# A change to a kernel

A Trainium2 kernel in raw Bass. Each change is traced through the code before it is run; then its result is given, and at the end why.

## The inputs

From the reference program:

~~~python
kernel_name = 'mk_prb_d2_jaxref_r8_0b889a'
~~~

The reference program's inputs, by name, type and shape:

~~~text
L0_attn_x: float32 [4, 512, 256]
L0_attn_Wz: float32 [256, 256]
L0_attn_bz: float32 [256]
L0_attn_Wn: float32 [256, 256]
L0_attn_bn: float32 [256]
L0_ffn_router_w: float32 [8, 256]
L0_ffn_gate_w: float32 [8, 256, 176]
L0_ffn_up_w: float32 [8, 256, 176]
L0_ffn_down_w: float32 [8, 176, 256]
L0_ffn_s_gate_w: float32 [256, 352]
L0_ffn_s_gate_b: float32 [352]
L0_ffn_s_up_w: float32 [256, 352]
L0_ffn_s_up_b: float32 [352]
L0_ffn_s_down_w: float32 [352, 256]
L0_ffn_s_down_b: float32 [256]
L1_attn_W_DKV_w: float32 [64, 256]
L1_attn_W_DKV_b: float32 [64]
L1_attn_W_UK_w: float32 [2048, 64]
L1_attn_W_UK_b: float32 [2048]
L1_attn_W_UV_w: float32 [2048, 64]
L1_attn_W_UV_b: float32 [2048]
L1_attn_W_KR_w: float32 [64, 128]
L1_attn_W_KR_b: float32 [64]
L1_attn_W_DQ_w: float32 [192, 256]
L1_attn_W_DQ_b: float32 [192]
L1_attn_W_UQ_w: float32 [2048, 192]
L1_attn_W_UQ_b: float32 [2048]
L1_attn_W_QR_w: float32 [64, 128]
L1_attn_W_QR_b: float32 [64]
L1_attn_W_O_w: float32 [256, 2048]
L1_attn_W_O_b: float32 [256]
L1_ffn_w_router: float32 [8, 256]
L1_ffn_wg: float32 [8, 640, 256]
L1_ffn_wu: float32 [8, 640, 256]
L1_ffn_wd: float32 [8, 256, 640]
L1_ffn_sg: float32 [2, 640, 256]
L1_ffn_su: float32 [2, 640, 256]
L1_ffn_sd: float32 [2, 256, 640]
~~~

## The kernel

This version passes the check below. Parts that the changes do not touch are left out, as marked.

~~~python
from contextlib import ExitStack
import concourse.bass as bass
from concourse import mybir
F32 = mybir.dt.float32
F32R = mybir.dt.float32r
I32 = mybir.dt.int32
U32 = mybir.dt.uint32
ALU = mybir.AluOpType
ACT = mybir.ActivationFunctionType
AX = mybir.AxisListType
P = 128
BATCH, SEQ, DIM = 4, 512, 256
TOKENS = BATCH * SEQ
NT = TOKENS // P
TPC = SEQ // P
KD = DIM // P
E = 8
TOPK = 2
MAX_TILES = (TOPK * TOKENS + E * (P - 1)) // P
SLOTS = MAX_TILES * P
EPS = 1e-5
PAIRS = NT // 2
# ... lines 23 to 28 left out
NSH = 2
def split_passes(a, b):
    return [(a[0], b[0]), (a[1], b[0]), (a[0], b[1])]
class Ctx:
    kept, phase = [], []
    def __init__(self, nc, stack):
        self.nc, self.stack = nc, stack
    def sb(self, name, shape, dt=F32):
        t = self.stack.enter_context(self.nc.sbuf_tensor(name, shape, dt))
        return t
    def sem(self, name):
        keep = name.startswith(("out_stored", "scattered", "gathered", "weights_in"))
        s = self.nc.alloc_semaphore(name=name)
        (self.kept if keep else self.phase).append(s)
        return s
def chain(engine, sem):
    count = [0]
    def link(ins):
        count[0] += 1
        ins.then_inc(sem, 1)
        engine.wait_ge(sem, count[0])
    return link
# ... lines 51 to 128 left out
def norm_route_scalar(act, G, n, ps, softmax):
# ... lines 130 to 135 left out
    if softmax:
        act.wait_ge(n.rmax_ready, 1)
        act.activation(n.rexp[:, :, :], n.probs[:, :, :], ACT.Exp).then_inc(n.score_ready, 1)
    else:
        act.wait_ge(n.rmax_ready, 1)
        act.activation(n.rexp[:, :, :], n.probs[:, :, :], ACT.Exp, scale=-1.0).then_inc(n.score_ready, 1)
def norm_route_vector(dve, G, n, ps, x, x_landed, softmax):
# ... lines 143 to 147 left out
    for t in range(NT):
        if x_landed is not None and t % TPC == 0:
            dve.wait_ge(x_landed[t // TPC], 16)
        dve.bn_stats(n.stats[:, t, :], x[:, t, :]).then_inc(n.stat_done, 1)
# ... lines 152 to 172 left out
    def each(a):
        return a.unsqueeze(2).to_broadcast(wide)
    if softmax:
# ... lines 176 to 182 left out
        link(dve.tensor_tensor(n.probs[:, :, :], n.rexp[:, :, :], each(n.rmax[:, :]), ALU.mult))
    else:
        dve.wait_ge(n.logits_done, 1)
        dve.tensor_scalar(n.probs[:, :, :], ps[:, 4, 0:P].rearrange("p (t e) -> p t e", e=E), -88.0, None, ALU.max
# ... lines 187 to 234 left out
def scatter_gpsimd(pool, G, n, sorted_x):
    for r in range(TOPK):
        pool.wait_ge(n.slots_ready, r + 1)
        for t in range(NT):
            pool.wait_ge(n.xn_ready, t + 1)
            pool.indirect_dma_start(sorted_x[:, :], bass.IndirectOffsetOnAxis(ap=G.slot[:, r, t:t + 1], axis=0),
                                    n.xn[:, t, :], None).then_inc(n.scattered, 16)
class Routed:
    def __init__(self, c, L, hidden, rows, banks):
        self.L, self.I, self.rows, self.n = L, hidden, rows, hidden // rows
# ... lines 245 to 269 left out
    def step(t, load):
        if load:
            row = sp.snap(P * t + P)
            sp.wait_ge(R.x_tr, t + 1)
            sp.dma_start(R.xg[:, :], sorted_x[bass.ds(row, P), :]).then_inc(R.x_in, 16)
        row = sp.snap(P * t - P)
        sp.wait_ge(R.y_up, t)
        sp.dma_start(sorted_y[bass.ds(row, P), :], R.y[:, :]).then_inc(R.y_stored, 16)
# ... lines 278 to 284 left out
def rtensor(pe, G, R, W, ps, eid_ready, weights_landed):
    wide, down0 = 2 * R.I, KD * 2 * R.I
    def x_transposes(value):
        pe.wait_ge(R.x_in, 16 * value)
        for k in range(KD):
            last = pe.transpose(ps[:, 4, k * P:(k + 1) * P], R.xg[:, k * P:(k + 1) * P], G.ident[:, :])
        last.then_inc(R.x_tr, 1)
    def gate_up(t, value):
        e = pe.value_load(G.eid[0:1, bass.ds(t, 1)], min_val=0, max_val=E - 1)
        at = pe.snap(e * R.stride)
        if weights_landed is not None:
            ready = pe.snap(16 * e + 16)
            pe.wait_ge(weights_landed, ready)
# ... lines 298 to 304 left out
    def down(t, value, before):
        e = pe.value_load(G.eid[0:1, bass.ds(t, 1)], min_val=0, max_val=E - 1)
        at = pe.snap(e * R.stride)
        pe.wait_ge(R.h_up, value)
        if before is not None:
            pe.wait_ge(R.y_up, before)
        for c in range(R.n):
            last = pe.matmul(ps[:, 7, 0:DIM], R.hT[:, c * P:(c + 1) * P],
                             W[0:R.rows, bass.ds(at + (down0 + c * DIM), DIM)], start=(c == 0), stop=(c == R.n - 1))
        last.then_inc(R.dn_done, 1)
    def h_transposes(value):
        pe.wait_ge(R.h_done, value)
        for c in range(R.n):
            last = pe.transpose(ps[0:R.rows, 5 + c // 4, (c % 4) * P:(c % 4) * P + P],
                                R.h[:, c * R.rows:(c + 1) * R.rows], G.ident[:, :])
        last.then_inc(R.h_tr, 1)
# ... lines 321 to 338 left out
def rscalar(act, R, ps):
    gw = R.banks // 2 if R.banks > 1 else 1
    def x_up(value):
        act.wait_ge(R.x_tr, value)
        act.activation(R.xT[:, :], ps[:, 4, 0:DIM], ACT.Copy).then_inc(R.x_up, 1)
    def silu(value):
        act.wait_ge(R.gu_done, value)
        src = ps[:, 0, 0:R.I] if R.banks == 1 else ps[:, 0:gw, 0:R.width]
        dst = R.silu[:, :] if R.banks == 1 else R.silu[:, :].rearrange("p (b w) -> p b w", b=gw)
        act.activation(dst, src, ACT.Silu).then_inc(R.silu_done, 1)
    def y_up(value, stored):
        act.wait_ge(R.dn_done, value)
        if stored is not None:
            act.wait_ge(R.y_stored, stored)
        act.activation(R.y[:, :], ps[:, 7, 0:DIM], ACT.Copy).then_inc(R.y_up, 1)
# ... lines 354 to 366 left out
def rvector(dve, R, ps):
    gw = R.banks // 2 if R.banks > 1 else 1
    def h(value):
        dve.wait_ge(R.silu_done, value)
        up = ps[:, 0, R.I:2 * R.I] if R.banks == 1 else ps[:, gw:2 * gw, 0:R.width]
        dst, s = (R.h[:, :], R.silu[:, :]) if R.banks == 1 else (
            R.h[:, :].rearrange("p (b w) -> p b w", b=gw), R.silu[:, :].rearrange("p (b w) -> p b w", b=gw))
        dve.tensor_tensor(dst, up, s, ALU.mult).then_inc(R.h_done, 1)
    def h_up(value):
        dve.wait_ge(R.h_tr, value)
        n = min(R.n, 4)
        if R.n > 4:
            dve.tensor_copy(R.hT[:, 4 * P:R.n * P], ps[0:R.rows, 6, 0:(R.n - 4) * P])
        dve.tensor_copy(R.hT[:, 0:n * P], ps[0:R.rows, 5, 0:n * P]).then_inc(R.h_up, 1)
# ... lines 381 to 385 left out
def gather_gpsimd(pool, G, R, sorted_y, first, second, gathered):
    pool.wait_ge(R.y_stored, 16 * MAX_TILES)
    for t in range(NT):
        for r, dst in enumerate((first, second)):
            pool.indirect_dma_start(dst[:, t, :], None, sorted_y[:, :],
                                    bass.IndirectOffsetOnAxis(ap=G.slot[:, r, t:t + 1], axis=0)
                                    ).then_inc(gathered[t // TPC], 16)
def combine_vector(dve, G, acc, first, second, gathered, summed):
    for t in range(NT):
        dve.wait_ge(gathered[t // TPC], 16 * TOPK * TPC)
        dve.scalar_tensor_tensor(out=acc[:, t, :], in0=first[:, t, :], scalar=G.weight[:, 0, t:t + 1],
                                 in1=acc[:, t, :], op0=ALU.mult, op1=ALU.add).then_inc(summed, 1)
        dve.wait_ge(summed, 2 * t + 1)
        dve.scalar_tensor_tensor(out=acc[:, t, :], in0=second[:, t, :], scalar=G.weight[:, 1, t:t + 1],
                                 in1=acc[:, t, :], op0=ALU.mult, op1=ALU.add).then_inc(summed, 1)
class LoopChain:
    def __init__(self, engine, sem, i, per):
        self.engine, self.sem, self.i, self.per, self.k = engine, sem, i, per, 0
    def __call__(self, ins):
        self.k += 1
        ins.then_inc(self.sem, 1)
        self.engine.wait_ge(self.sem, self.per * self.i + self.k)
    def close(self):
        assert self.k == self.per
def split_gpsimd(pool, raw, hi, lo, landed, steps, count):
    if landed is not None:
        pool.wait_ge(landed, 16)
    pool.tensor_copy(hi, raw).then_inc(steps, 1)
    pool.wait_ge(steps, count + 1)
    pool.tensor_tensor(lo, raw, hi, ALU.subtract).then_inc(steps, 1)
    return count + 2
# ... lines 417 to 455 left out
def layer0(nc, G, ps, A, sorted_x, sorted_y, x_dram):
    with ExitStack() as stack:
        c = Ctx(nc, stack)
        n = NormRoute(c, 0)
        R = Routed(c, 0, I0, C0, 1)
        x = c.sb("x", [P, NT, DIM])
        W = c.sb("experts0", [P, E * R.stride])
# ... lines 463 to 484 left out
        GATE, UP = [6, 4, 6], [7, 5, 7]
# ... lines 486 to 488 left out
        CHUNK = TPC * DIM
# ... lines 490 to 508 left out
            def _(pool):
                k = split_gpsimd(pool, gw[:, :, :], gw_hi[:, :, :], gw_lo[:, :, :], gw_in, wsplit, 0)
                k = split_gpsimd(pool, su[:, :, :], su_hi[:, :, :], su_lo[:, :, :], su_in, wsplit, k)
                k = split_gpsimd(pool, sd[:, :, :], sd_hi[:, :, :], sd_lo[:, :, :], sd_in, wsplit, k)
                k = split_gpsimd(pool, db[:, :], db_hi[:, :], db_lo[:, :], db_in, wsplit, k)
                pool.wait_ge(zeroed, 16)
                scatter_gpsimd(pool, G, n, sorted_x)
                gather_gpsimd(pool, G, R, sorted_y, n.xn, x, gathered)
# ... lines 517 to 578 left out
                    def silu(ci):
                        rows = S0[ci]
                        act.wait_ge(gate_done, 3 * i + (ci + 1))
                        act.activation(hf[0:rows, ci, :], ps[0:rows, GATE[ci], :], ACT.Silu,
                                       bias=sb[0:rows, ci:ci + 1]).then_inc(silu_done, 1)
                    def round_h(ci):
                        rows = S0[ci]
                        act.wait_ge(hf_done, 3 * i + (ci + 1))
                        act.activation(hs_hi[0:rows, ci, :], hf[0:rows, ci, :], ACT.Copy).then_inc(hhi_done, 1)
# ... lines 588 to 605 left out
                    def gru(e):
                        dve.wait_ge(gates_done, 6 * i + (5 + e))
                        link(dve.scalar_tensor_tensor(out=s[:, e, :], in0=ps[:, KD + e, :], scalar=gb05[:, e:e + 1],
                                                      in1=s[:, e, :], op0=ALU.add, op1=ALU.max))
                        link(dve.tensor_tensor(z[:, e, :], z[:, e, :], s[:, e, :], ALU.mult))
                        dve.tensor_tensor_scan(h[:, e, :], keep[:, e, :], z[:, e, :], 0.5, ALU.mult,
                                               ALU.add).then_inc(gru_h, 1)
                    def shared(ci):
                        rows = S0[ci]
                        dve.wait_ge(up_done, 3 * i + (ci + 1))
                        dve.wait_ge(silu_done, 3 * i + (ci + 1))
                        dve.scalar_tensor_tensor(out=hf[0:rows, ci, :], in0=ps[0:rows, UP[ci], :],
                                                 scalar=sb[0:rows, 3 + ci:4 + ci], in1=hf[0:rows, ci, :],
                                                 op0=ALU.add, op1=ALU.mult).then_inc(hf_done, 1)
                    def rest(ci):
                        rows = S0[ci]
                        dve.wait_ge(hhi_done, 3 * i + (ci + 1))
                        dve.tensor_tensor(hs_lo[0:rows, ci, :], hf[0:rows, ci, :], hs_hi[0:rows, ci, :],
                                          ALU.subtract).then_inc(hs_split, 1)
# ... lines 625 to 642 left out
def layer1_shared(nc, G, ps, A, sorted_x):
    with ExitStack() as stack:
        c = Ctx(nc, stack)
        n = NormRoute(c, 1)
        NC = I1 // C1
# ... lines 648 to 659 left out
            def _(sp):
                sp.dma_start(n.rw[:, :, :], A["L1_router"]).then_inc(n.rw_landed, 16)
                sp.dma_start(raw[:, :], A["s1"][:, 0, :]).then_inc(raw_in, 16)
                sp.wait_ge(wsplit, 2)
                sp.dma_start(raw[:, :], A["s1"][:, 1, :]).then_inc(raw_in, 16)
            @block.gpsimd
            def _(pool):
                split_gpsimd(pool, raw[:, :], w_hi[:, :], w_lo[:, :], raw_in, wsplit, 0)
                scatter_gpsimd(pool, G, n, sorted_x)
                pool.wait_ge(n.scattered, 16 * TOPK * NT)
            def down(pe, i, ci):
                if ci == 0:
                    pe.wait_ge(acc_free, i + 1)
                pe.wait_ge(hs_split, NC * i + (ci + 1))
                for t in range(TPC):
                    h2 = [a[:, ci, t * P:(t + 1) * P] for a in (hs_hi, hs_lo)]
                    w2 = [w[:, down0 + ci * DIM:down0 + (ci + 1) * DIM] for w in (w_hi, w_lo)]
                    for q, (a, b) in enumerate(split_passes(h2, w2)):
                        last = pe.matmul(ps[:, 4 + t, 0:DIM], a, b, start=(ci == 0 and q == 0),
                                         stop=(ci == NC - 1 and q == 2))
                return last
# ... lines 681 to 713 left out
                        def silu(ci):
                            act.wait_ge(gate_done, NC * i + (ci + 1))
                            if ci >= 2:
                                act.wait_ge(hs_split, NC * i + (ci - 1))
                            act.activation(hf[:, ci % 2, :], ps[:, 2 * (ci % 2), :], ACT.Silu).then_inc(silu_done, 1)
                        def round_h(ci):
                            act.wait_ge(hf_done, NC * i + (ci + 3))
                            act.activation(hs_hi[:, ci, :], hf[:, ci % 2, :], ACT.Copy).then_inc(hhi_done, 1)
# ... lines 722 to 741 left out
                        def product(ci):
                            dve.wait_ge(up_done, NC * i + (ci + 1))
                            dve.wait_ge(silu_done, NC * i + (ci + 1))
                            dve.tensor_tensor(hf[:, ci % 2, :], ps[:, 2 * (ci % 2) + 1, :], hf[:, ci % 2, :], ALU.mult
                                              ).then_inc(hf_done, 1)
                        def rest(ci):
                            dve.wait_ge(hhi_done, NC * i + (ci + 1))
                            dve.tensor_tensor(hs_lo[:, ci, :], hf[:, ci % 2, :], hs_hi[:, ci, :], ALU.subtract
                                              ).then_inc(hs_split, 1)
# ... lines 751 to 758 left out
def layer1_routed(nc, G, ps, A, sorted_x, sorted_y, W):
    with ExitStack() as stack:
        c = Ctx(nc, stack)
        R = Routed(c, 1, I1, C1, 4)
# ... lines 763 to 765 left out
            def _(sp):
                rsync(sp, R, sorted_x, sorted_y, (ready, 1))
            @block.gpsimd
            def _(pool):
                pool.sem_inc(ready, 1)
                for e in range(E):
                    pool.dma_start(W[:, e * R.stride:(e + 1) * R.stride],
                                   A["e1"][:, e * R.stride:(e + 1) * R.stride]).then_inc(weights_in, 16)
                    pool.wait_ge(weights_in, 16 * (e + 1))
            @block.tensor
            def _(pe):
                rtensor(pe, G, R, W, ps, ready, weights_in)
            @block.scalar
            def _(act):
                rscalar(act, R, ps)
            @block.vector
            def _(dve):
                rvector(dve, R, ps)
HEADS, HD = 16, 128
QC, KVC = 192, 64
QR = [96, 97]
HP = HEADS // 2
HALF = 2
SCALE = float(HD) ** -0.5
def attention(nc, G, ps, A, sorted_y, out_dram, stored):
    with ExitStack() as stack:
# ... lines 792 to 794 left out
        M = c.sb("M", [P, HP, DIM])
# ... lines 796 to 819 left out
def absorb(nc, c, G, ps, A, N_hi, N_lo, U_hi, U_lo, M, obias, onesrow, dq_hi, dq_lo, dk_hi, dk_lo, dq_b, dk_b,
# ... lines 821 to 824 left out
    GH = 4
    with nc.Block() as block:
        @block.sync
        def _(sp):
            sp.dma_start(uq[:, :, :], A["uq"]).then_inc(q_in, 16)
            sp.dma_start(uk[:, :, :], A["uk"]).then_inc(k_in, 16)
            sp.dma_start(uv[:, :, :], A["uv"]).then_inc(v_in, 16)
            sp.dma_start(wo[:, :, :], A["wo"]).then_inc(o_in, 16)
            sp.dma_start(dq[:, :, :], A["dq"]).then_inc(d_in, 16)
            sp.dma_start(dk[:, :, :], A["dk"]).then_inc(d_in, 16)
            sp.dma_start(dq_b[:, :], A["dq_b"]).then_inc(b_in, 16)
            sp.dma_start(dk_b[:, :], A["dk_b"]).then_inc(b_in, 16)
            sp.dma_start(uv_b[:, :], A["uv_b"]).then_inc(b_in, 16)
            sp.dma_start(o_b[:, :], A["o_b"]).then_inc(b_in, 16)
            sp.wait_ge(b_in, 64)
        @block.gpsimd
        def _(pool):
            pool.memset(onesrow[:, :], 1.0)
            pool.wait_ge(d_in, 32)
            pool.tensor_copy(dq_hi[:, :, :], dq[:, :, :]).then_inc(dhi, 1)
            pool.tensor_copy(dk_hi[:, :, :], dk[:, :, :]).then_inc(dhi, 1)
            pool.wait_ge(dhi, 2)
            pool.tensor_tensor(dq_lo[:, :, :], dq[:, :, :], dq_hi[:, :, :], ALU.subtract).then_inc(dsplit, 1)
            pool.tensor_tensor(dk_lo[:, :, :], dk[:, :, :], dk_hi[:, :, :], ALU.subtract).then_inc(dsplit, 1)
            pool.wait_ge(dsplit, 2)
        @block.tensor
        def _(pe):
# ... lines 852 to 861 left out
            pe.wait_ge(v_in, 32)
            for p in range(HP):
                if p >= 2:
                    pe.wait_ge(m_up, 2 * (p - 1))
# ... lines 866 to 876 left out
        def _(act):
            for g in range(HEADS // GH):
                for ch in range(2):
                    act.wait_ge(n_mm, 2 * g + ch + 1)
                    src = ps[0:QR[ch], 2 * (g % 2) + ch, 0:GH * (KVC + 1)].rearrange("p (h c) -> p h c", h=GH)
                    dst = N_hi[0:QR[ch], ch, :].rearrange("p (h c) -> p h c", c=KVC)[:, GH * g:GH * (g + 1), :]
                    act.activation(dst, src[:, :, 0:KVC], ACT.Copy).then_inc(n_hi, 1)
                    act.activation(U_hi[0:QR[ch], ch, GH * g:GH * (g + 1)], src[:, :, KVC], ACT.Copy).then_inc(n_hi, 1)
        @block.vector
        def _(dve):
            for g in range(HEADS // GH):
                for ch in range(2):
# ... lines 889 to 894 left out
                    dve.tensor_tensor(lo, src[:, :, 0:KVC], hi, ALU.subtract).then_inc(n_lo, 1)
            for p in range(HP):
                dve.wait_ge(m_mm, p + 1)
                for r in range(2):
# ... lines 899 to 912 left out
        def span(b):
            return slice(b * SEQ, (b + 1) * SEQ)
# ... lines 915 to 964 left out
                        act.wait_ge(cq_mm, 2 * b + 2)
                        for m in range(2):
                            act.activation(cq[0][0:QR[0], m, span(b)], ps[0:QR[0], bank + m, :], ACT.Identity,
                                           bias=dq_b[:, m:m + 1]).then_inc(cq_hi, 1)
                    if b >= 1:
                        a, bank = b - 1, 4 * ((b - 1) % 2)
                        act.wait_ge(tr_mm, 2 * a + 1)
                        act.activation(vall[:, 0, a * TPC:(a + 1) * TPC, :],
                                       ps[:, bank + 3, :].rearrange("p (t c) -> p t c", t=TPC)[:, :, 0:KVC], ACT.Copy
                                       ).then_inc(vall_hi, 1)
            @block.vector
            def _(dve):
                for b in range(BATCH + 1):
                    if b < BATCH:
                        bank = 4 * (b % 2)
                        dve.wait_ge(ckv_hi, b + 1)
                        dve.scalar_tensor_tensor(out=ckv[1][:, span(b)], in0=ps[:, bank + 2, :], scalar=dk_b[:, 0:1],
                                                 in1=ckv[0][:, span(b)], op0=ALU.add, op1=ALU.subtract
                                                 ).then_inc(ckv_lo, 1)
                        for m in range(2):
                            dve.wait_ge(cq_hi, 2 * b + (m + 1))
                            dve.scalar_tensor_tensor(out=cq[1][0:QR[0], m, span(b)], in0=ps[0:QR[0], bank + m, :],
                                                     scalar=dq_b[:, m:m + 1], in1=cq[0][0:QR[0], m, span(b)],
                                                     op0=ALU.add, op1=ALU.subtract).then_inc(cq_lo, 1)
                    if b >= 1:
                        a, bank = b - 1, 4 * ((b - 1) % 2)
                        dve.wait_ge(tr_mm, 2 * a + 2)
                        dve.tensor_copy(vall[:, 1, a * TPC:(a + 1) * TPC, :],
                                        ps[:, bank + 2, :].rearrange("p (t c) -> p t c", t=TPC)[:, :, 0:KVC]
                                        ).then_inc(vall_lo, 1)
                        dve.wait_ge(qb_mm, b)
                        dve.tensor_copy(qb[:, a * TPC:(a + 1) * TPC, :],
                                        ps[:, bank, 0:TPC * HEADS].rearrange("p (t h) -> p t h", t=TPC)
                                        ).then_inc(qb_up, 1)
            @block.gpsimd
            def _(pool):
                for i, (part, value) in enumerate(((v1[:, :, KVC:P], 1.0), (v0[:, :, KVC:P], 0.0))):
                    pool.memset(part.bitcast(F32), value).then_inc(ones_set, 1)
                    pool.wait_ge(ones_set, i + 1)
                pool.wait_ge(ob_up, 1)
                for b in range(BATCH):
                    pool.wait_ge(cq_mm, 2 * b + 2)
                    for part in range(2):
                        pool.memset(cq[part][QR[0]:QR[1], 1, span(b)].bitcast(F32), 1.0 - part).then_inc(ones_set, 1)
                        pool.wait_ge(ones_set, 2 * b + (part + 3))
                    tiles = G.acc[:, b * TPC:(b + 1) * TPC, :]
                    pool.tensor_tensor(tiles, tiles, obias_all[:, :].unsqueeze(1).to_broadcast([P, TPC, DIM]), ALU.add
                                       ).then_inc(ob_add, 1)
                    pool.wait_ge(ob_add, b + 1)
def attend(nc, c, G, ps, sorted_y, out_dram, stored, N, M, cq, ckv, vall, v1, v0, qb):
    ckc = [c.sb(f"ckc_{s}", [P, SEQ], F32R) for s in ("hi", "lo")]
    qs = c.sb("qs", [P, 4, SEQ], F32R)
    mx, full, shift = c.sb("mx", [P, TPC]), c.sb("full", [P, TPC]), c.sb("shift", [P, 2, TPC])
    diag = c.sb("diag", [P, 2, TPC, P], F32R)
    pf = c.sb("pf", [P, 2, HALF * SEQ])
    p_hi, p_lo = c.sb("p_hi", [P, 2, HALF * SEQ], F32R), c.sb("p_lo", [P, 2, HALF * SEQ], F32R)
    num, den = c.sb("num", [P, 2, SEQ]), c.sb("den", [P, 2, SEQ])
    O = c.sb("O", [P, HP, SEQ])
    index, wfix = c.sb("index", [P, TOPK, TPC], U32), c.sb("wfix", [P, TOPK, TPC])
    rows = c.sb("rows", [P, TOPK, TPC, DIM])
    (ckc_hi, ckc_lo, v1_up, v0_up, qp_mm, q_hi, q_lo, mx_mm, mx_done, full_done, shift_done, diag_done, st_mm,
     exps, lo_a, lo_b, pv_mm, drained, inverted, normed, op_mm, oadd, fixed, gathered, summed) = (
         c.sem(f"{s}_at") for s in (
             "ckc_hi", "ckc_lo", "v1_up", "v0_up", "qp_mm", "q_hi", "q_lo", "mx_mm", "mx_done", "full_done",
             "shift_done", "diag_done", "st_mm", "exps", "lo_a", "lo_b", "pv_mm", "drained", "inverted", "normed",
             "op_mm", "oadd", "fixed", "gathered", "summed"))
    QB, PVB = 6, 7
    LEAD = 4
    HC = SEQ // 2
    ROUTED = TOPK * TPC
    def heads(b, h):
        return HEADS * b + h
    def sequences(engine, step, tail):
        for s in range(LEAD):
            step(0, s, False)
        with engine.Fori(0, BATCH - 1) as b:
            for s in range(LEAD, HEADS + LEAD):
                step(b, s, False)
        for s in range(LEAD, HEADS + 1):
            step(BATCH - 1, s, True)
        tail(BATCH - 1)
    def begins(b):
        return isinstance(b, int) and b == 0
    def normalised(s):
        return ((s - 3) // 2, 0) if s % 2 else ((s - 4) // 2, 1)
    def nothing(b):
        pass
    with nc.Block() as block:
        @block.sync
        def _(sp):
            for b in range(BATCH):
                sp.wait_ge(oadd, 2 * b + 2)
                sp.dma_start(out_dram.rearrange("(t p) d -> p t d", p=P)[:, b * TPC:(b + 1) * TPC, :],
                             G.acc[:, b * TPC:(b + 1) * TPC, :]).then_inc(stored, 16)
            sp.wait_ge(stored, 16 * BATCH)
        @block.gpsimd
        def _(pool):
            def make_diag(b, h):
                pool.wait_ge(shift_done, heads(b, h + 1))
                pool.tensor_tensor(diag[:, h % 2, :, :], G.ident[:, :].unsqueeze(1).to_broadcast([P, TPC, P]),
                                   shift[:, h % 2, :].unsqueeze(2).to_broadcast([P, TPC, P]), ALU.mult
                                   ).then_inc(diag_done, 1)
            def normalise(b, s):
                p, half = normalised(s)
                pool.wait_ge(inverted, 2 * HP * b + (2 * p + half + 1))
                cols = slice(half * HC, (half + 1) * HC)
                pool.tensor_tensor(O[:, p % HP, cols], num[:, p % 2, cols], den[:, p % 2, cols], ALU.mult
                                   ).then_inc(normed, 1)
            def step(b, s, last):
                k = s % HEADS
                if k == 0 and s < HEADS or s == HEADS and not last:
                    here = b + s // HEADS
                    if s == HEADS:
                        pool.wait_ge(summed, ROUTED * b + ROUTED)
                    pool.tensor_copy(index[:, :, :], G.slot[:, :, bass.ds(TPC * here, TPC)]).then_inc(fixed, 1)
                    pool.tensor_copy(wfix[:, :, :], G.weight[:, :, bass.ds(TPC * here, TPC)]).then_inc(fixed, 1)
                    pool.wait_ge(fixed, 2 * here + 2)
                if not (last and s + 1 >= HEADS):
                    make_diag(b, s + 1)
                if k < ROUTED and not (last and s >= HEADS):
                    r, j = k % TOPK, k // TOPK
                    pool.indirect_dma_start(rows[:, r, j, :], None, sorted_y[:, :],
                                            bass.IndirectOffsetOnAxis(ap=index[:, r, j:j + 1], axis=0)
                                            ).then_inc(gathered, 16)
                if s == HEADS + 3:
                    pool.wait_ge(op_mm, 2 * b + 1)
                if s >= 3:
                    normalise(b, s)
                if not (last and s >= HEADS):
                    pool.wait_ge(exps, 4 * HEADS * b + (4 * s + 4))
                    for i in range(2):
                        cols = slice(i * SEQ, (i + 1) * SEQ)
                        pool.tensor_tensor(p_lo[:, 1, cols], pf[:, 1, cols], p_hi[:, 1, cols], ALU.subtract
                                           ).then_inc(lo_b, 1)
                if s == HEADS + 3:
                    pool.wait_ge(op_mm, 2 * b + 2)
            def tail(b):
                normalise(b, HEADS + 1)
                normalise(b, HEADS + 2)
            make_diag(0, 0)
            sequences(pool, step, tail)
        @block.tensor
        def _(pe):
            def q_proj(b, p, first=False):
                if not first:
                    pe.wait_ge(q_lo, heads(b, 2 * p))
                    if p == HP + 3:
                        pe.wait_ge(oadd, 2 * b + 2)
                here = b + p // HP
                for ch in range(2):
                    at = 2 * (p % HP) * KVC
                    n2 = [w[0:QR[ch], ch, at:at + 2 * KVC] for w in N]
                    c2 = [w[0:QR[ch], ch, bass.ds(SEQ * here, SEQ)] for w in cq]
                    for q, (u, v) in enumerate(split_passes(n2, c2)):
                        done = pe.matmul(ps[:, QB, :], u, v, start=(ch == 0 and q == 0), stop=(ch == 1 and q == 2))
                done.then_inc(qp_mm, 1)
            def maxima(b, h, half, first=False):
                if half == 0:
                    pe.wait_ge(q_lo, heads(b, h + 1))
                if not first:
                    pe.wait_ge(mx_done, 2 * HEADS * b + (2 * h + half))
                for i in range(2):
                    t = 2 * half + i
                    done = pe.matmul(ps[:, i, :], qs[:, h % 4, t * P:(t + 1) * P],
                                     ckv[0][:, bass.ds(SEQ * (b + h // HEADS), SEQ)], start=True, stop=True)
                done.then_inc(mx_mm, 1)
            def scores(b, h, half, first=False):
                if half == 0:
                    pe.wait_ge(diag_done, heads(b, h + 1))
                    if h % HEADS == 0:
                        pe.wait_ge(ckc_hi, b + (h // HEADS + 1))
                        pe.wait_ge(ckc_lo, b + (h // HEADS + 1))
                if not first:
                    pe.wait_ge(exps, 4 * HEADS * b + (4 * (h - 1) + 2 * half + 2))
                for i in range(HALF):
                    t, out = HALF * half + i, ps[:, 2 + 2 * half + i, :]
                    pe.matmul(out, ckc[0][:, t * P:(t + 1) * P], qs[:, h % 4, :], start=True, stop=False)
                    pe.matmul(out, ckc[1][:, t * P:(t + 1) * P], qs[:, h % 4, :], start=False, stop=False)
                    done = pe.matmul(out, G.ones[:, :], diag[:, h % 2, :, :].rearrange("p t c -> p (t c)"),
                                     start=False, stop=True)
                done.then_inc(st_mm, 1)
            def values(b, h, half, first=False):
                if half == 0:
                    if not first:
                        pe.wait_ge(drained, 2 * HEADS * b + 2 * h)
                    if h % HEADS == 0:
                        pe.wait_ge(v1_up, b + (h // HEADS + 1))
                        pe.wait_ge(v0_up, b + (h // HEADS + 1))
                    pe.wait_ge(lo_a, heads(b, h + 1))
                for i in range(HALF):
                    if half == 1:
                        pe.wait_ge(lo_b, 2 * HEADS * b + (2 * h + i + 1))
                    t, cols = HALF * half + i, slice(i * SEQ, (i + 1) * SEQ)
                    for q, (u, v) in enumerate(((v1, p_hi), (v1, p_lo), (v0, p_hi))):
                        done = pe.matmul(ps[:, PVB, :], u[:, t, :], v[:, half, cols],
                                         start=(t == 0 and q == 0), stop=(t == TPC - 1 and q == 2))
                if half == 1:
                    done.then_inc(pv_mm, 1)
            def output(b, half, last=False):
                pe.wait_ge(normed, 2 * HP * b + (2 * (HP - 1) + half + 1))
                pe.wait_ge(q_lo, heads(b, HEADS) if last else heads(b, HEADS + 4))
                if half == 1:
                    pe.wait_ge(oadd, 2 * b + 1)
                for i in range(2):
                    t = 2 * half + i
                    for p in range(HP):
                        done = pe.matmul(ps[:, QB, i * DIM:(i + 1) * DIM], O[:, p, t * P:(t + 1) * P], M[:, p, :],
                                         start=(p == 0), stop=(p == HP - 1))
                done.then_inc(op_mm, 1)
            def step(b, s, last):
                here, more, first = not (last and s >= HEADS), not (last and s + 1 >= HEADS), begins(b) and s == 0
                if more:
                    maxima(b, s + 1, 0)
                if not first:
                    values(b, s - 1, 0, begins(b) and s == 1)
                if here:
                    scores(b, s, 0, first)
                if more:
                    maxima(b, s + 1, 1)
                if not first:
                    values(b, s - 1, 1)
                if s == HEADS + 3:
                    output(b, 1)
                if here:
                    scores(b, s, 1, first)
                if s == HEADS + 2:
                    output(b, 0)
                if s % 2 == 1 and not (last and (s + 3) // 2 >= HP):
                    q_proj(b, (s + 3) // 2)
            def tail(b):
                output(b, 0, True)
                output(b, 1, True)
            q_proj(0, 0, True)
            q_proj(0, 1)
            maxima(0, 0, 0, True)
            maxima(0, 0, 1)
            sequences(pe, step, tail)
        @block.scalar
        def _(act):
            def q_up(b, p):
                act.wait_ge(qp_mm, HP * b + (p + 1))
                for r in range(2):
                    act.activation(qs[0:KVC, (2 * p + r) % 4, :], ps[r * KVC:(r + 1) * KVC, QB, :],
                                   ACT.Copy).then_inc(q_hi, 1)
            def fix_keys(here):
                act.activation(ckc[0][:, :], ckv[0][:, bass.ds(SEQ * here, SEQ)].bitcast(F32), ACT.Copy
                               ).then_inc(ckc_hi, 1)
            def fix_values(here):
                act.activation(v1[:, :, 0:KVC], vall[:, 0, bass.ds(TPC * here, TPC), :].bitcast(F32), ACT.Copy
                               ).then_inc(v1_up, 1)
            def exponentials(b, s, half):
                src = ps[:, 2 + 2 * half:4 + 2 * half, :].rearrange("p b c -> p (b c)")
                if not (begins(b) and s == 0):
                    if half == 0:
                        act.wait_ge(lo_a, heads(b, s))
                    else:
                        act.wait_ge(lo_b, 2 * HEADS * b + 2 * s)
                act.activation(pf[:, half, :], src, ACT.Exp, scale=SCALE).then_inc(exps, 1)
                act.activation(p_hi[:, half, :], src, ACT.Exp, scale=SCALE).then_inc(exps, 1)
            def drain(b, h):
                p, at = h // 2, (h % 2) * KVC
                act.wait_ge(pv_mm, heads(b, h + 1))
                if h % 2 == 0 and not (begins(b) and p < 2):
                    act.wait_ge(normed, 2 * HP * b + 2 * (p - 1))
                act.activation(num[at:at + KVC, p % 2, :], ps[0:KVC, PVB, :], ACT.Copy).then_inc(drained, 1)
                act.activation(den[at:at + KVC, p % 2, :], ps[KVC:P, PVB, :], ACT.Copy).then_inc(drained, 1)
            def step(b, s, last):
                here = not (last and s >= HEADS)
                if here:
                    act.wait_ge(st_mm, 2 * HEADS * b + (2 * s + 1))
                    exponentials(b, s, 0)
                if not (begins(b) and s == 0):
                    drain(b, s - 1)
                if s == HEADS and not last:
                    fix_values(b + 1)
                if here:
                    act.wait_ge(st_mm, 2 * HEADS * b + (2 * s + 2))
                    if s == HEADS - 1 and not last:
                        fix_keys(b + 1)
                    exponentials(b, s, 1)
                if s % 2 == 1 and not (last and (s + 3) // 2 >= HP):
                    q_up(b, (s + 3) // 2)
            q_up(0, 0)
            q_up(0, 1)
            fix_keys(0)
            fix_values(0)
            sequences(act, step, nothing)
        @block.vector
        def _(dve):
            def q_rest(b, p):
                for r in range(2):
                    h = 2 * p + r
                    dve.wait_ge(q_hi, heads(b, h + 1))
                    dve.tensor_tensor(qs[KVC:P, h % 4, :], ps[r * KVC:(r + 1) * KVC, QB, :],
                                      qs[0:KVC, h % 4, :], ALU.subtract).then_inc(q_lo, 1)
            def fix_keys(here):
                dve.tensor_copy(ckc[1][:, :], ckv[1][:, bass.ds(SEQ * here, SEQ)]).then_inc(ckc_lo, 1)
            def fix_values(here):
                dve.tensor_copy(v0[:, :, 0:KVC], vall[:, 1, bass.ds(TPC * here, TPC), :]).then_inc(v0_up, 1)
            def row_max(b, h, half):
                dve.wait_ge(mx_mm, 2 * HEADS * b + (2 * h + half + 1))
                dve.tensor_reduce(mx[:, 2 * half:2 * half + 2], ps[:, 0:2, :], AX.X, ALU.max).then_inc(mx_done, 1)
            def row_shift(b, h):
                bias = qb[:, bass.ds(TPC * (b + h // HEADS), TPC), h % HEADS]
                dve.wait_ge(mx_done, 2 * HEADS * b + (2 * h + 2))
                dve.tensor_tensor(full[:, :], mx[:, :], bias, ALU.add).then_inc(full_done, 1)
                dve.wait_ge(full_done, heads(b, h + 1))
                dve.tensor_tensor(shift[:, h % 2, :], bias, full[:, :], ALU.subtract).then_inc(shift_done, 1)
            def invert(b, s):
                p, half = normalised(s)
                dve.wait_ge(drained, 2 * HEADS * b + 4 * (p + 1))
                part = den[:, p % 2, half * HC:(half + 1) * HC]
                dve.reciprocal(part, part).then_inc(inverted, 1)
            def add_output(b, half):
                dve.wait_ge(op_mm, 2 * b + (half + 1))
                dve.wait_ge(summed, ROUTED * b + ROUTED)
                tiles = G.acc[:, bass.ds(TPC * b + 2 * half, 2), :].rearrange("p t d -> p (t d)")
                dve.tensor_tensor(tiles, ps[:, QB, :], tiles, ALU.add).then_inc(oadd, 1)
            def add_routed(b, k):
                r, j = k % TOPK, k // TOPK
                tile = G.acc[:, bass.ds(TPC * b + j, 1), :].rearrange("p a d -> p (a d)")
                dve.wait_ge(gathered, 16 * ROUTED * b + 16 * ROUTED)
                if r > 0:
                    dve.wait_ge(summed, ROUTED * b + k)
                dve.scalar_tensor_tensor(out=tile, in0=rows[:, r, j, :], scalar=wfix[:, r, j:j + 1], in1=tile,
                                         op0=ALU.mult, op1=ALU.add).then_inc(summed, 1)
            def step(b, s, last):
                here, more = not (last and s >= HEADS), not (last and s + 1 >= HEADS)
                if more:
                    row_max(b, s + 1, 0)
                if s == HEADS + 3:
                    add_output(b, 0)
                if s >= 3:
                    invert(b, s)
                if more:
                    row_max(b, s + 1, 1)
                    row_shift(b, s + 1)
                if s == HEADS and not last:
                    dve.wait_ge(pv_mm, heads(b, HEADS))
                    fix_values(b + 1)
                if here:
                    dve.wait_ge(exps, 4 * HEADS * b + (4 * s + 2))
                    dve.tensor_tensor(p_lo[:, 0, :], pf[:, 0, :], p_hi[:, 0, :], ALU.subtract).then_inc(lo_a, 1)
                if s == HEADS - 1 and not last:
                    dve.wait_ge(st_mm, 2 * HEADS * b + 2 * HEADS)
                    fix_keys(b + 1)
                if s == HEADS + 3:
                    add_output(b, 1)
                if s % 2 == 1 and not (last and (s + 3) // 2 >= HP):
                    q_rest(b, (s + 3) // 2)
                if ROUTED <= s < 2 * ROUTED:
                    add_routed(b, s - ROUTED)
            def tail(b):
                invert(b, HEADS + 1)
                invert(b, HEADS + 2)
                add_output(b, 0)
                add_output(b, 1)
            q_rest(0, 0)
            q_rest(0, 1)
            fix_keys(0)
            fix_values(0)
            row_max(0, 0, 0)
            row_max(0, 0, 1)
            row_shift(0, 0)
            sequences(dve, step, tail)
def program(nc, A, x_dram, out_dram):
    sorted_x = nc.dram_tensor("sorted_x", (SLOTS, DIM), F32, kind="Internal").ap()
    sorted_y = nc.dram_tensor("sorted_y", (SLOTS, DIM), F32, kind="Internal").ap()
    class G:
        pass
    with ExitStack() as stack:
        Ctx.kept, Ctx.phase = [], []
        c = Ctx(nc, stack)
        ps = stack.enter_context(nc.psum_tensor("ps", [P, 8, 512], F32))
        stored = c.sem("out_stored")
        G.acc = c.sb("acc", [P, NT, DIM])
        G.xT_hi = c.sb("xT_hi", [P, KD, TOKENS], F32R)
        G.xT_lo = c.sb("xT_lo", [P, KD, TOKENS], F32R)
        make_constants(nc, c, G)
        layer0(nc, G, ps, A, sorted_x, sorted_y, x_dram)
        layer1_shared(nc, G, ps, A, sorted_x)
        stride1 = KD * 2 * I1 + (I1 // C1) * DIM
        with nc.sbuf_tensor("experts1", [P, E * stride1], F32) as W:
            layer1_routed(nc, G, ps, A, sorted_x, sorted_y, W)
        nc.clear_and_free_semaphores(Ctx.phase)
        nc.all_engine_barrier()
        attention(nc, G, ps, A, sorted_y, out_dram, stored)
def kernel(**inputs):
    import numpy as np
    import concourse.bacc as bacc
    from concourse.bass_utils import run_bass_kernel_spmd
    a = {k: np.asarray(v) for k, v in inputs.items()}
    def rows(w, p=P):
        return w.reshape(-1, p, w.shape[-1]).transpose(1, 0, 2)
    def cols(v):
        out = np.zeros((-(-v.size // P), P), v.dtype)
        out.reshape(-1)[:v.size] = v
        return out.T
    def padded(w):
        out = np.zeros((-(-w.shape[0] // P) * P, w.shape[1]), w.dtype)
        out[:w.shape[0]] = w
        return rows(out)
    def experts(gate, up, down, p):
        gu = np.concatenate([gate, up], 2)
        ne = gu.shape[0]
        gu = gu.reshape(ne, KD, P, -1).transpose(2, 0, 1, 3).reshape(P, ne, -1)
        d = down.reshape(ne, -1, p, DIM).transpose(2, 0, 1, 3).reshape(p, ne, -1)
        dp = np.zeros((P,) + d.shape[1:], d.dtype)
        dp[:p] = d
        return np.concatenate([gu, dp], 2).reshape(P, -1)
    host = {
        "L0_router": rows(a["L0_ffn_router_w"].T),
        "gru_w": rows(np.concatenate([a["L0_attn_Wz"].T, a["L0_attn_Wn"].T], 1)),
        "gru_b": np.concatenate([cols(a["L0_attn_bz"]), cols(a["L0_attn_bn"])], 1),
        "s0_gu": rows(np.concatenate([a["L0_ffn_s_gate_w"], a["L0_ffn_s_up_w"]], 1)),
        "s0_d": padded(a["L0_ffn_s_down_w"]),
        "s0_b": np.concatenate([cols(a["L0_ffn_s_gate_b"]), cols(a["L0_ffn_s_up_b"])], 1),
        "s0_db": a["L0_ffn_s_down_b"].reshape(1, DIM),
        "e0": experts(a["L0_ffn_gate_w"], a["L0_ffn_up_w"], a["L0_ffn_down_w"], C0),
    }
    bias_column = lambda w, b, n: np.concatenate([w.reshape(HEADS, HD, n), b.reshape(HEADS, HD, 1)], 2)
    host.update({
        "L1_router": rows(a["L1_ffn_w_router"].T),
        "s1": experts(a["L1_ffn_sg"].transpose(0, 2, 1), a["L1_ffn_su"].transpose(0, 2, 1),
                      a["L1_ffn_sd"].transpose(0, 2, 1), C1).reshape(P, NSH, -1),
        "e1": experts(a["L1_ffn_wg"].transpose(0, 2, 1), a["L1_ffn_wu"].transpose(0, 2, 1),
                      a["L1_ffn_wd"].transpose(0, 2, 1), C1),
        "uq": bias_column(a["L1_attn_W_UQ_w"], a["L1_attn_W_UQ_b"], QC).transpose(1, 0, 2),
        "uk": bias_column(a["L1_attn_W_UK_w"], a["L1_attn_W_UK_b"], KVC).transpose(1, 0, 2),
        "uv": a["L1_attn_W_UV_w"].reshape(HEADS, HD, KVC).transpose(1, 0, 2),
        "wo": a["L1_attn_W_O_w"].reshape(DIM, HEADS, HD).transpose(2, 1, 0),
        "dq": rows(a["L1_attn_W_DQ_w"].T),
        "dk": rows(np.concatenate([a["L1_attn_W_DKV_w"].T] * 2, 1)),
        "dq_b": a["L1_attn_W_DQ_b"].reshape(2, QR[0]).T,
        "dk_b": np.concatenate([a["L1_attn_W_DKV_b"]] * 2).reshape(P, 1),
        "uv_b": a["L1_attn_W_UV_b"].reshape(HEADS, HD).T,
        "o_b": a["L1_attn_W_O_b"].reshape(1, DIM),
    })
    host = {k: np.ascontiguousarray(v) for k, v in host.items()}
    x = np.ascontiguousarray(a["L0_attn_x"]).reshape(TOKENS, DIM)
    nc = bacc.Bacc("TRN2", target_bir_lowering=False, num_devices=1)
    A = {k: nc.dram_tensor(f"in_{k}", v.shape, F32, kind="ExternalInput").ap() for k, v in host.items()}
    x_dram = nc.dram_tensor("in_x", x.shape, F32, kind="ExternalInput").ap()
    out_dram = nc.dram_tensor("out", (TOKENS, DIM), F32, kind="ExternalOutput").ap()
    program(nc, A, x_dram, out_dram)
    arrays = {f"in_{k}": v for k, v in host.items()}
    arrays["in_x"] = x
    r = run_bass_kernel_spmd(nc, [arrays], core_ids=[0])
    return r.results[0]["out"].reshape(BATCH, SEQ, DIM)
~~~

## The check

Each version is built for the chip and then run in the instruction-level simulator with its race detector on. The run must end, and the outputs must be finite and agree with the reference within bounds. A version can fail by a data race, a semaphore race, a deadlock, NaN or inf, wrong values, a read of memory that it has not written, or a refusal by the build. The simulator fills memory that was never written with NaN and refuses most reads of bytes that still belong to an earlier tile. The race detector takes semaphore waits and drains, with what follows from them, as order. Queue order serves between TensorE's matmuls and transposes, except in the row-tile case below; on another engine it does not order a compute instruction's write after an earlier compute instruction's read, whatever the distance. It also counts as data races, when nothing orders them, two engines on one PSUM bank and 32-partition quadrant, reads included; two matmuls from different row tiles of one tiling mode into one bank and quadrant; and two Pool instructions in which different Q7 cores both read or both write the same 16 partitions, the cores being counted from each operand's start partition. A wait on an engine's compute instruction covers its earlier compute instructions. Most reads of SBUF or PSUM bytes last written under another tensor's name are refused, padding included.

## Change 1, to the kernel above

~~~diff
--- before.py
+++ after.py
@@ -1294,6 +1294,8 @@
                     row_max(b, s + 1, 0)
                 if s == HEADS + 3:
                     add_output(b, 0)
+                if s % 2 == 0 and s > 0 and not (last and (s + 2) // 2 >= HP):
+                    q_rest(b, (s + 2) // 2)
                 if s >= 3:
                     invert(b, s)
                 if more:
@@ -1310,8 +1312,6 @@
                     fix_keys(b + 1)
                 if s == HEADS + 3:
                     add_output(b, 1)
-                if s % 2 == 1 and not (last and (s + 3) // 2 >= HP):
-                    q_rest(b, (s + 3) // 2)
                 if ROUTED <= s < 2 * ROUTED:
                     add_routed(b, s - ROUTED)
             def tail(b):
~~~

### Trace

1. Hunks, in order.
   - Hunk 1, vector `step`: adds `q_rest(b, (s + 2) // 2)` on even s > 0, after `row_max(b, s + 1, 0)` and `add_output(b, 0)`, before `invert`. It touches `qs`, PSUM bank `QB` = 6, `q_hi` and `q_lo`.
   - Hunk 2: removes `q_rest(b, (s + 3) // 2)` from the end of odd steps, after `add_output(b, 1)`. Same objects.

2. Are all pairs still produced once?
   - Before: s=1 gives p=2, s=3 gives p=3, loop s=5..19 gives p=4..11, and the last batch s=5..11 gives p=4..7.
   - After: s=2 gives p=2, loop s=4..18 gives p=3..10, and the last batch s=4..12 gives p=3..7.
   - Pair 11 of batch b is now pair 3 of batch b+1 at s=4. Its wait is `heads(b, h + 1)`: 16(b+1)+7 = 16b+23, the value that pair 11 used. Counts agree, and `q_lo` ends at the same total.

3. Does the later `q_rest` close a cycle?
   - At even s, `row_max(b, s + 1, 0)` needs `maxima(b, s + 1, 0)`, which waits for `q_lo` at 16b+s+2. Pair s/2 ran at step s-2 and supplies exactly that. At s=2 the value is 4, from the prologue.
   - At odd s+1, head s+2 lies in pair (s+2)/2, done in step s.
   - `q_proj(b, p)` at PE step s-1 waits `q_lo` for 2p = s+2, again from step s-2.
   - ACT's `q_up` at step s-1 comes after exponentials and a drain, which need DVE work of step s-1 at most.
   - No cycle appears.

4. Is `qs` still safe? Pair p at step s writes heads s+2 and s+3, in the slots of s-2 and s-1. `q_rest` waits `q_hi`, which follows `qp_mm`, and the PE issues that `q_proj` after `scores(b, s - 1, 1)`. Matmuls complete in program order by the Trainium skill's TensorE page, so those reads have ended. This closes on `act.wait_ge(qp_mm, HP * b + (p + 1))`.

5. Who overwrites bank 6 after `q_rest` reads it? Two writers exist.
   - `q_proj` waits `q_lo` for every earlier pair: `pe.wait_ge(q_lo, heads(b, 2 * p))`. That closes the successive projections.
   - `output` writes `ps[:, QB, i * DIM:(i + 1) * DIM]` across all 128 partitions. Its own wait is `heads(b, HEADS + 4)`, that is 16b+20.

6. Trace b=0 around s=17 and 18.
   - PE step 17 ends with `q_proj(0, 10)`, which fills bank 6 with heads 20 and 21. `q_up(0, 10)` and `q_rest(0, 10)` must both read it.
   - `q_lo` reaches 20 after pair 9 and 22 after pair 10. So `output(0, 0)`'s wait at 20 does not cover pair 10.
   - What covered it before? DVE ran `q_rest(0, 10)` at the end of step 17, then `row_max(0, 19, 0)` in step 18. PE step 18 runs `maxima(0, 19, 1)` before `output(0, 0)`, waiting `mx_done` at 2·19+1 = 39. That value is posted by `row_max(0, 19, 0)`, and a wait on an engine's compute instruction covers its earlier compute instructions. Hence both `q_rest` reads, and through `q_hi` the ACT reads, were ordered.
   - After the change, `q_rest(0, 10)` sits in DVE step 18 behind `row_max(0, 19, 0)`. `mx_done` 39 no longer covers it.

7. Does any other PE wait up to `output(0, 0)` cover it?
   - `values(0, 17, ·)`: `drained` 34 is from `drain(16)` in ACT step 17, before `q_up`; `lo_a` 18 is from DVE step 17; `lo_b` 35 and 36 are from Pool step 17.
   - `scores(0, 18, 0)`: `diag_done` 19 follows `row_shift(0, 18)`, DVE step 17; `exps` 70 is from ACT step 17.
   - `scores(0, 18, 1)`: `exps` 72 is posted by `exponentials(0, 17, 1)`, before `q_up(0, 10)` in that ACT step.
   - `output(0, 0)`: `normed` 15 is `normalise` at s=17, following `invert(0, 17)` in DVE step 17; `q_lo` 20 is pair 9.
   - None reaches DVE step 18's `q_rest` or ACT's `q_up(0, 10)`.

8. Consequence. The output matmul may write bank 6, all quadrants, while ACT or DVE still reads heads 20 and 21. The PSUM page of the Trainium skill says hardware neither arbitrates nor stalls such a pair. Overwriting could also corrupt queries, but the missing order exists on every schedule.

9. Remaining places. `output(b, 0, True)` in the tail waits `q_lo` 16b+16, after pair 7, the final one, so it closes. `output(b, 1)` waits `oadd` 2b+1, from `add_output(b, 0)` in DVE step 19, after the moved `q_rest` of step 18. `q_proj(b, 11)` waits `oadd` 2b+2.

10. Weighing. Counts, progress and `qs` hold. The one fault is the lost transitive order between `q_rest(b, 10)` with `q_up(b, 10)` and `output(b, 0)` on bank 6, met first at b=0, s=18. The forecast is a data race report there, ahead of any value comparison.

Verdict before the run: it fails with a data race (chance of passing: 4 in 100).

### Result

The version failed with a data race.

~~~text
PsumBankConflict: PSUM bank conflict (core 0): PE WRITE(ps) and the earlier DVE READ(ps) both use PSUM bank 6, partitions 0-31, and nothing orders them: the earlier instruction is DVE instruction #797 and engine PE is only synchronized with DVE instructions through #796.
Prior Instruction I-6963 : DVE TensorTensor wait:S[q_hi_at]>=R[DVE_tmp_6960] out=[dt.float32r@qs_set+131072:[[2048, 64], [1, 512]]] in=[dt.float32@ps_set+3072:[[4096, 64], [1, 512]], dt.float32r@qs_set:[[2048, 64], [1, 512]]] op=AluOpType.subtract  update:S[q_lo_at]++1
Current Instruction I-5197 :  PE Matmult wait:S[q_lo_at]>=R[PE_tmp_5140] out=[dt.float32@ps_set+3072:[[4096, 128], [1, 256]]] in=[dt.float32@M_set:[[2048, 128], [1, 256]], dt.float32@O_set:[[4096, 128], [1, 128]]] start_tensor_calc=True stop_tensor_calc=False tile_size=(128, 128) tile_position=(0, 0) 
~~~

## Trying a fix

Steps 6 and 7 found this fault: DVE #797 is `q_rest(0, 10)` reading bank 6, beyond #796, the latest DVE instruction the PE is synchronized with; the matmul is `output(0, 0)`, whose `q_lo` wait stops at 20. Only 22 covers pair 10, so that wait must rise.

~~~diff
--- before.py
+++ after.py
@@ -1163,5 +1163,5 @@
             def output(b, half, last=False):
                 pe.wait_ge(normed, 2 * HP * b + (2 * (HP - 1) + half + 1))
-                pe.wait_ge(q_lo, heads(b, HEADS) if last else heads(b, HEADS + 4))
+                pe.wait_ge(q_lo, heads(b, HEADS) if last else heads(b, HEADS + 6))
                 if half == 1:
                     pe.wait_ge(oadd, 2 * b + 1)
~~~

At 16b+22 both subtractions of pair 10 have ended, and through `q_hi` both ACT copies, so bank 6 is free. The new risk is deadlock. DVE step 18 reaches `q_rest` after `row_max(b, 19, 0)`, whose `maxima` the PE issued before `output(b, 0)`; `q_proj(b, 10)` belongs to PE step 17. Pair 11 is projected only after `output(b, 1)`, so 22 is reachable and not overrun. The tail keeps 16b+16. A hidden fault elsewhere seems unlikely. Chance of passing: 93 in 100.

The patched version passed the check.

The run confirms that the wait at 16b+22 orders pair 10's bank 6 reads before `output(b, 0)` and lets the program finish; the patched version was not run on a chip. The patch cures the fault. Raising `q_lo` was not the only way, as "must rise" suggests: a PE wait before that output for `mx_done` at 32b+40, posted by `row_max(b, 19, 1)` after the moved `q_rest`, would also order it. `output(b, 1)` shares the raised line, though its `oadd` wait already covered it. The printed code shows no other place to mend.

## Why change 1 failed

The rule comes from the message and from the Trainium skill's PSUM page: two engines on one bank and quadrant need ordering, and hardware does not arbitrate.

Before the change, `q_rest(b, 10)` closed DVE step 17, so the PE's wait for a later `row_max` covered its reads. The direct `q_lo` threshold was already too low. A chip would be exposed to a collision error or corrupted queries; not run.

The trace in hindsight. The forecast before the first run was right, and by the right cause. Steps 6 and 7 decided it, and recounting gives the same values. The result settles the DVE half of step 8. The unordered `q_up` read by ACT is not named in the message, though it follows from the printed waits and is closed by the same repaired wait, since `q_rest` waits for `q_hi`. The patched version's pass supports step 9's closing of the other `QB` accesses and step 3's finding of no cycle.

To carry over. When a PSUM access is moved later in its engine's stream, recheck each later access by another engine to the same bank and quadrant: a semaphore threshold that was too low may have been covered only by another wait on an instruction that used to follow the moved access.
